# A change to a kernel

A Trainium2 kernel in raw Bass. Each change is traced through the code before it is run; then its result is given, and at the end why.

## The kernel

This version passes the check below. Parts that the changes do not touch are left out, as marked.

~~~python
from contextlib import ExitStack
import concourse.bass as bass
from concourse import mybir
ALU = mybir.AluOpType
ACT = mybir.ActivationFunctionType
F32 = mybir.dt.float32
BF16 = mybir.dt.bfloat16
I32 = mybir.dt.int32
AX = mybir.AxisListType.X
DVE = (mybir.EngineType.DVE,)
PE = (mybir.EngineType.PE,)
SP = (mybir.EngineType.SP,)
P = 128
U = 5
# ... lines 15 to 17 left out
def gps_layer(nc, x, src, dst, edge_weight, gnn_W, gnn_b, Wq, Wk, Wv, Wm, W1, W2, g1, b1, g2, b2,
              gate_w, gate_b, ew1, ew2, ew3, out):
    N, C = x.shape
    KC = C // P
    NT = -(-N // P)
    LAST = N - (NT - 1) * P
    TURNS = NT // U
    E = src.shape[0]
    GE = 25
    EP = N // GE
    NG = E // (EP * GE)
# ... lines 29 to 37 left out
    NE = gate_w.shape[1]
    EH = ew1.shape[2]
    EHC = EH // P
    ETILES = (2 * N + NE * (P - 1)) // P
# ... lines 42 to 53 stand in the diff
        def sem(name):
            return ctx.enter_context(nc.semaphore(name))
        xn = sb("xn", [P, NT, C])
        xnT = sb("xnT", [P, KC, NT * P])
# ... lines 58 to 61 left out
        iota = sb("iota", [P, P])
        iota1 = sb("iota1", [P, P])
        before = sb("before", [P, P])
        after = sb("after", [P, P])
# ... lines 66 to 80 left out
        values = sb("values", [P, U, KC, P + 1])
        KV = sb("KV", [P, KC, P + 1])
        KVd = sb("KVd", [P, KC, P + HPC])
        logits = sb("logits", [P, NT, NE])
        slots = sb("slots", [P, 2, NT], I32)
        slot_parts = sb("slot_parts", [P, 2, 2, NT], I32)
        token = sb("token", [P, NT, 2])
# ... lines 88 to 93 stand in the diff
        epsc = sb("epsc", [P, 1])
# ... lines 95 to 101 stand in the diff
        bin_f = sb("bin_f", [EP, NG * GE])
        piece = sb("piece", [EP, PIECES, NG * GE], BF16)
        in_bin = sb("in_bin", [EP, BINS, GE])
        count = sb("count", [EP, 1 + BINS * GE])
# ... lines 106 to 110 left out
        place_i = sb("place_i", [EP, 3, GE], I32)
# ... lines 112 to 116 left out
        pairs = [sb(f"pairs{h}", [1, 2, STEPS], I32) for h in range(2)]
        gather_i = [sb(f"gather_i{h}", [P, GT], I32) for h in range(2)]
# ... lines 119 to 121 left out
        hot = xn[:, :, :].rearrange("p t c -> p (t c)")[:, 0:STEPS * P].rearrange("p (k c) -> p k c", c=P)
        at = [NT * C]
        def ring(width, slots_=U, start=None):
            if start is not None:
                at[0] = start
            a = arena[:, at[0]:at[0] + slots_ * width].rearrange("p (s c) -> p s c", c=width)
            at[0] += slots_ * width
            return a
        tok = ring(C)
        feat = ring(C)
        neg = ring(C)
        wide = ring(2 * C)
        assert at[0] <= 2 * NT * C
        e_xT = ring(C, 2, 0)
        e_act = ring(EH, 2)
        e_hid = ring(EH, 2)
        e_y = ring(C, 2)
        e_space = xnT[:, :, :].rearrange("p k n -> p (k n)")
        slot_size = 2 * KC * EH + EHC * C
        e_slots = [arena[:, at[0] + s * slot_size:at[0] + (s + 1) * slot_size] for s in range(WS - 1)] + [e_space[:, 0:slot_size]]
        e_w1, e_w2, e_w3 = ([a[:, b:b + n] for a in e_slots]
                            for b, n in ((0, KC * EH), (KC * EH, KC * EH), (2 * KC * EH, EHC * C)))
        assert at[0] + (WS - 1) * slot_size <= 2 * NT * C
        e_x = e_space[:, slot_size:slot_size + WS * C].rearrange("p (s c) -> p s c", c=C)
# ... lines 146 to 151 stand in the diff
        n3 = ring(C)
# ... lines 153 to 161 stand in the diff
            for s in shape:
                n *= s
            a = arena[:, r_at[0]:r_at[0] + n]
            r_at[0] += n
# ... lines 166 to 169 left out
        bank = [psum[:, i * 512:(i + 1) * 512] for i in range(8)]
# ... lines 171 to 176 left out
        edges_loaded, weights_loaded, first_weights, zero_pad = sem("edges_loaded"), sem("weights_loaded"), sem("first_weights"), sem("zero_pad")
        consts_ready, var_ready, std_ready, xn_ready, xn_stored = sem("consts_ready"), sem("var_ready"), sem("std_ready"), sem("xn_ready"), sem("xn_stored")
        x_loaded = [sem(f"x_loaded{i}") for i in range(TURNS)]
        gnn_turned, gnnT_ready = sem("gnn_turned"), sem("gnnT_ready")
        ring_tok, ring_turned, ring_feat, ring_kept = sem("ring_tok"), sem("ring_turned"), sem("ring_feat"), sem("ring_kept")
        ring_kv, ring_v, ring_kexp, ring_k = sem("ring_kv"), sem("ring_v"), sem("ring_kexp"), sem("ring_k")
        kv_summed, kvd_ready = sem("kv_summed"), sem("kvd_ready")
        counts_ready, prefix_ready, record_ready, ordered_ready, list_ready = sem("counts_ready"), sem("prefix_ready"), sem("record_ready"), sem("ordered_ready"), sem("list_ready")
        hot_ready, met, flushed, group_added = sem("hot_ready"), sem("met"), sem("flushed"), sem("group_added")
        gathered = [[sem(f"gathered{h}_{q}") for q in range(GT // GC)] for h in range(2)]
        scaled, places_ready, slot_hot_ready = sem("scaled"), sem("places_ready"), sem("slot_hot_ready")
        x_back, x_base = sem("x_back"), sem("x_base")
        ring_q, ring_qneg, ring_qexp, ring_qelu = sem("ring_q"), sem("ring_qneg"), sem("ring_qexp"), sem("ring_qelu")
        ring_att, ring_msg, ring_msgT, ring_msgT_sb = sem("ring_att"), sem("ring_msg"), sem("ring_msgT"), sem("ring_msgT_sb")
        ring_mm, ring_n1, ring_n1T, ring_n1T_sb = sem("ring_mm"), sem("ring_n1"), sem("ring_n1T"), sem("ring_n1T_sb")
        ring_h, ring_h_sb, ring_h2, ring_h2_read = sem("ring_h"), sem("ring_h_sb"), sem("ring_h2"), sem("ring_h2_read")
        ring_nbr, ring_nbrT, ring_nbrT_sb, ring_gnn, ring_gnn_sb, ring_x1 = sem("ring_nbr"), sem("ring_nbrT"), sem("ring_nbrT_sb"), sem("ring_gnn"), sem("ring_gnn_sb"), sem("ring_x1")
        ring_n3, n3_stored, ring_n3T, ring_n3T_sb, ring_gate, logits_made = sem("ring_n3"), sem("n3_stored"), sem("ring_n3T"), sem("ring_n3T_sb"), sem("ring_gate"), sem("logits_made")
        ring_var = [sem(f"ring_var{n}") for n in range(3)]
        ring_std = [sem(f"ring_std{n}") for n in range(3)]
# ... lines 197 to 209 stand in the diff
            return t + 1
        def tile_of(a, i, j):
            return a[:].rearrange("p (a b) c -> p a b c", b=U)[:, bass.ds(i, 1), j, :].rearrange("p a c -> p (a c)")
        def xnT_of(k, i, j):
            return xnT[:, k, :].rearrange("p (a b c) -> p a b c", b=U, c=P)[:, bass.ds(i, 1), j, :].rearrange("p a c -> p (a c)")
        def edges_of(a, g):
            return a.rearrange("p (g c) -> p g c", c=GE)[:, bass.ds(g, 1), :].rearrange("p g c -> p (g c)")
# ... lines 217 to 221 left out
        def _(sp):
            sp.sem_inc(n3_stored, 16)
            for i in range(TURNS - 1):
                sp.dma_start(xn[:, i * U:(i + 1) * U, :], x_tiles[:, i * U:(i + 1) * U, :]).then_inc(x_loaded[i], 16)
            sp.dma_start(xn[:, NT - U:NT - 1, :], x_tiles[:, NT - U:NT - 1, :]).then_inc(x_loaded[TURNS - 1], 16)
            sp.wait_ge(zero_pad, 1)
            sp.dma_start(xn[0:LAST, NT - 1, :], x[(NT - 1) * P:N, :]).then_inc(x_loaded[TURNS - 1], 16)
            chunks = "(k p) n -> p k n"
            for a, b in ((gnn_raw[:, :, :], gnn_W), (wkv[:, :, 0:C], Wk), (wkv[:, :, C:2 * C], Wv)):
                sp.dma_start(a, b.rearrange(chunks, p=P)).then_inc(first_weights, 16)
            for a, b in ((src_i, src), (dst_i, dst), (wgt[:, :], edge_weight)):
                sp.dma_start(a, b.rearrange("(p c) -> p c", p=EP)).then_inc(edges_loaded, 16)
            loads = [(wq[:, :, :], Wq.rearrange(chunks, p=P)), (wm[:, :, :], Wm.rearrange(chunks, p=P)),
                     (w1[:, :, :], W1.rearrange(chunks, p=P)),
                     (w2[:, :, :], W2.rearrange(chunks, p=P)), (gw[:, :, :], gate_w.rearrange(chunks, p=P)),
                     (g2r[:, :], g2.rearrange("(a c) -> a c", a=1).to_broadcast([P, C])),
                     (bias_row[:, 0, :], b2.rearrange("(a c) -> a c", a=1).to_broadcast([P, C])),
                     (bias_row[:, 1, :], gnn_b.rearrange("(a c) -> a c", a=1).to_broadcast([P, C])),
                     (gate_row[:, :], gate_b.rearrange("(a c) -> a c", a=1).to_broadcast([P, NE]))]
            for a, b in loads:
                sp.dma_start(a, b).then_inc(weights_loaded, 16)
            with nc.allow_non_contiguous_dma(reason="two short columns"):
                for k in range(KC):
                    sp.dma_start(g1c[:, k:k + 1], g1[k * P:(k + 1) * P].rearrange("(p a) -> p a", a=1)).then_inc(weights_loaded, 16)
                    sp.dma_start(b1c[:, k:k + 1], b1[k * P:(k + 1) * P].rearrange("(p a) -> p a", a=1)).then_inc(weights_loaded, 16)
            sp.wait_ge(xn_ready, TURNS)
# ... lines 248 to 253 stand in the diff
                else:
# ... lines 255 to 261 stand in the diff
                for a, tiles, rest in ((x_again, x_tiles, x), (xn_again, xn_tiles, xn_rows)):
                    sp.dma_start(a[:, 0:U - 1, :], tiles[:, i * U:i * U + U - 1, :]).then_inc(x_back, 16)
                    if i < TURNS - 1:
                        sp.dma_start(a[:, U - 1, :], tiles[:, i * U + U - 1, :]).then_inc(x_back, 16)
                    else:
                        sp.dma_start(a[0:LAST, U - 1, :], rest[(NT - 1) * P:N, :]).then_inc(x_back, 16)
                if i >= 1:
                    store_n3(i - 1)
            store_n3(TURNS - 1)
            def e_owner(q, s):
                return nc.values_load(owner[0:1, :].rearrange("p (a b) -> p a b", b=WS)[:, bass.ds(q, 1), s], engines=SP,
                                   min_val=0, max_val=NE - 1,
                                   skip_runtime_bounds_check_because="it is a minimum with NE - 1 of a count")
            def e_load_weights(e, s, kinds):
                for w, b, k in kinds:
                    sp.dma_start(w[s].rearrange("p (k n) -> p k n", k=k),
                                 b.rearrange("e (k p) n -> e p k n", p=P)[bass.ds(e, 1), :, :, :].rearrange("e p k n -> (e p) k n"))\
                        .then_inc(e_weights[s], 16)
            up, down = ((e_w1, ew1, KC), (e_w2, ew2, KC)), ((e_w3, ew3, EHC),)
            sp.wait_ge(slots_ready, 1)
            sp.wait_ge(n3_stored, 16 + 16 * TURNS + 16)
# ... lines 283 to 288 stand in the diff
                    n = q * WS + s
                    e = e_owner(q, s)
                    sp.wait_ge(e_h2, n - WS + 3)
                    sp.nop(nofuse=True)
                    e_load_weights(e, s, up)
# ... lines 294 to 317 stand in the diff
                act.wait_ge(var_ready, i + 1)
                act.activation(x_root[:, 0, own], x_stat[:, own, 7], ACT.Sqrt, bias=epsc[:, 0:1]).then_inc(std_ready, 1)
            def slot_hot(g, part=0, parts=1):
                own = slice(part * GE // parts, (part + 1) * GE // parts)
# ... lines 322 to 324 left out
                for c in range(own.start, own.stop):
                    act.activation(in_slot[:, c, :], iota[0:EP, :], ACT.Abs, bias=place_f[:, 0, c:c + 1])
# ... lines 327 to 330 left out
            def kv_rows(i):
                act.wait_ge(xn_ready, i + 1)
                for j in range(U):
                    act.wait_ge(ring_turned, free(i * U + j))
                    act.activation(tok[:, j, :], xn[:, i * U + j, :], ACT.Copy).then_inc(ring_tok, 1)
            def kv_features(i):
                for j in range(U):
                    t = i * U + j
                    act.wait_ge(ring_turned, ready(t))
                    act.wait_ge(ring_kept, free(t))
                    act.activation(feat[:, j, :], bank[j][:, 0:C], ACT.Copy).then_inc(ring_feat, 1)
# ... lines 342 to 349 left out
            act.activation(gnnT[:, :, :], bank[5][:, :].rearrange("p (k n) -> p k n", k=KC), ACT.Copy).then_inc(gnnT_ready, 1)
            for i in range(TURNS):
                if i + 1 < TURNS:
                    kv_rows(i + 1)
                for j in range(U):
                    act.wait_ge(ring_kv, ready(i * U + j))
# ... lines 356 to 358 left out
                    act.activation(values[:, j, :, 0:P], bank[j][:, C:2 * C].rearrange("p (m c) -> p m c", m=KC), ACT.Copy).then_inc(ring_v, 1)
# ... lines 360 to 387 left out
            act.wait_ge(group_added, NG)
            def q_exp(i, j):
                act.wait_ge(ring_qneg, ready(i * U + j))
                act.nop(nofuse=True)
                act.activation(neg[:, j, :], neg[:, j, :], ACT.Exp).then_inc(ring_qexp, 1)
            def copy_out(i, j, produced, b, to, done):
                act.wait_ge(produced, ready(i * U + j))
                act.nop(nofuse=True)
                act.activation(to, bank[b][:, 0:C], ACT.Copy).then_inc(done, 1)
# ... lines 397 to 402 left out
            def std(n, i, j):
                act.wait_ge(ring_var[n], ready(i * U + j))
                act.nop(nofuse=True)
                act.activation(stat[:, n, j, 8:9], stat[:, n, j, 7:8], ACT.Sqrt, bias=epsc[:, 0:1]).then_inc(ring_std[n], 1)
            def n1_turned(i, j):
                act.wait_ge(ring_n1T, ready(i * U + j))
# ... lines 409 to 413 left out
            def hidden(i, j):
                act.wait_ge(ring_h, ready(i * U + j))
# ... lines 416 to 442 left out
            with act.Fori(1, TURNS) as i:
                dense(i, i - 1)
            for j in range(U + 1):
                if j < U:
                    std(2, TURNS - 1, j)
                if j >= 1:
                    n3_turned(TURNS - 1, j - 1)
            act.wait_ge(logits_neg, 1)
            act.activation(logits[:, :, :], logits[:, :, :], ACT.Exp).then_inc(exp_ready, 1)
            for c in range(2):
                act.wait_ge(etiles_made, c + 1)
                act.activation(numbered[:, c, :, 0, :], in_etile[:, c, :, :], ACT.Copy, scale=token[:, 0, 0:1]).then_inc(row_numbers, 1)
            act.preload_act_table(ACT.Silu)
            with act.Fori(0, ETILES // 2) as i:
                for h in range(2):
                    n = 2 * i + h
                    act.wait_ge(e_h1, n + 3)
# ... lines 460 to 476 stand in the diff
                pool.sem_inc(s, U)
            pool.memset(xn[:, NT - 1, :], 0.0)
            pool.drain().then_inc(zero_pad, 1)
            pool.memset(epsc[:, :], LN_EPS)
            pool.memset(ones[:, :], 1.0)
            pool.memset(zero[:, :], 0.0)
            pool.memset(ident[:, :], 0.0)
            pool.memset(before[:, :], 1.0)
            pool.memset(after[:, :], 1.0)
            pool.memset(valid[:, :], 1.0)
            pool.memset(values[:, :, :, :], 1.0)
# ... lines 488 to 491 left out
            pool.affine_select(out=ident[:, :], in_=ident[:, :], compare_op=ALU.not_equal, fill=1.0, base=0,
                               pattern=[[-1, P]], channel_multiplier=1)
            pool.affine_select(out=before[:, :], in_=before[:, :], compare_op=ALU.is_gt, fill=0.0, base=0,
                               pattern=[[1, P]], channel_multiplier=-1)
            pool.affine_select(out=after[:, :], in_=after[:, :], compare_op=ALU.is_gt, fill=0.0, base=0,
                               pattern=[[-1, P]], channel_multiplier=1)
            pool.affine_select(out=valid[:, NT - 1:NT], in_=valid[:, NT - 1:NT], compare_op=ALU.is_gt, fill=0.0, base=LAST,
                               pattern=[[0, 1]], channel_multiplier=-1)
# ... lines 500 to 506 stand in the diff
                pool.wait_ge(list_ready, g + 1)
                if not first:
                    pool.wait_ge(group_added, g - 1)
                pool.nop(nofuse=True)
                for t in range(GT):
                    pool.indirect_dma_start(rows[h][:, t, :], None, xn_rows,
                                            bass.IndirectOffsetOnAxis(ap=gather_i[h][:, t:t + 1], axis=0)).then_inc(gathered[h][t // GC], 16)
            def keep_features(i):
                for j in range(U):
                    pool.wait_ge(ring_feat, ready(i * U + j))
# ... lines 517 to 521 left out
            with pool.Fori(0, TURNS - 1) as i:
# ... lines 523 to 526 left out
            keep_features(TURNS - 1)
# ... lines 528 to 530 left out
            with pool.Fori(0, (NG - 3) // 2) as i:
# ... lines 532 to 537 left out
            def base(i):
# ... lines 539 to 542 left out
                for j in range(U):
                    pool.tensor_tensor(x_again[:, j, :], x_again[:, j, :], bias_row[:, 0, :], ALU.add)
                pool.drain()
                for j in range(U):
                    pool.tensor_tensor(x_again[:, j, :], x_again[:, j, :], xn_again[:, j, :], ALU.add)
                pool.drain()
                for j in range(U):
                    pool.wait_ge(ring_gnn_sb, ready(i * U + j))
                    pool.nop(nofuse=True)
                    pool.tensor_tensor(x_again[:, j, :], x_again[:, j, :], nbr[:, j, :], ALU.add).then_inc(x_base, 1)
                pool.drain()
            pool.wait_ge(group_added, NG)
            with pool.Fori(0, TURNS) as i:
                base(i)
            for c in range(2):
                pool.wait_ge(etiles_made, c + 1)
                pool.tensor_tensor(numbered[:, c, :, 1, :], in_etile[:, c, :, :],
                                   token[:, :, 1].unsqueeze(2).to_broadcast([P, NT, ETILES]), ALU.mult).then_inc(tile_numbers, 1)
            def e_gather(s):
                pool.indirect_dma_start(e_x[:, s, :], None, n3_rows, bass.IndirectOffsetOnAxis(ap=e_at[:, s:s + 1], axis=0))\
                    .then_inc(e_rows[s], 16)
            pool.wait_ge(tokens_ready, 1)
            pool.wait_ge(n3_stored, 16 + 16 * TURNS + 16)
            pool.tensor_copy(e_at[:, :], token_of[:, 0:WS])
# ... lines 567 to 603 stand in the diff
                      ring_nbrT, ring_gnn, ring_n3T):
                pe.sem_inc(s, U)
            for s in (e_turned, e_h1, e_h2, e_out):
                pe.sem_inc(s, 2)
# ... lines 608 to 632 left out
            def kv_turn(i):
                for j in range(U):
                    pe.wait_ge(ring_tok, ready(i * U + j))
# ... lines 636 to 640 left out
            for i in range(TURNS):
# ... lines 642 to 648 left out
                for j in range(U):
                    pe.wait_ge(ring_feat, ready(i * U + j))
# ... lines 651 to 659 left out
                for j in range(U):
                    t = i * U + j
                    pe.wait_ge(ring_k, ready(t))
                    tokens = P if t < NT - 1 else LAST
# ... lines 664 to 705 left out
            pe.wait_ge(group_added, NG)
            def query(i, j):
                pe.wait_ge(ring_h2_read, free(i * U + j))
                pe.wait_ge(ring_kept, ready(i * U + j))
# ... lines 710 to 715 left out
            def turn_nbr(i, j):
                pe.wait_ge(ring_nbr, ready(i * U + j))
                pe.nop(nofuse=True)
                turn(j, nbr, 5 + j % 2).then_inc(ring_nbrT, 1)
            def project_nbr(i, j):
                pe.wait_ge(ring_nbrT_sb, ready(i * U + j))
# ... lines 722 to 727 left out
            def attend(i, j):
                pe.wait_ge(ring_qelu, ready(i * U + j))
# ... lines 730 to 734 left out
            def turn_msg(i, j):
                pe.wait_ge(ring_msg, ready(i * U + j))
                pe.nop(nofuse=True)
                turn(j, tok).then_inc(ring_msgT, 1)
            def merge(i, j):
                pe.wait_ge(ring_msgT_sb, ready(i * U + j))
                pe.nop(nofuse=True)
                project(j, wm, C).then_inc(ring_mm, 1)
            def turn_n1(i, j):
                pe.wait_ge(ring_n1, ready(i * U + j))
                pe.nop(nofuse=True)
                turn(j, tok).then_inc(ring_n1T, 1)
            def hidden(i, j):
                pe.wait_ge(ring_n1T_sb, ready(i * U + j))
# ... lines 749 to 755 left out
            def hidden_down(i, j):
                pe.wait_ge(ring_h_sb, ready(i * U + j))
# ... lines 758 to 762 left out
            def turn_n3(i, j):
                pe.wait_ge(ring_n3, ready(i * U + j))
                pe.nop(nofuse=True)
                turn(j, n3, 5 + j % 2).then_inc(ring_n3T, 1)
            def gate(i, j):
                pe.wait_ge(ring_n3T_sb, ready(i * U + j))
# ... lines 769 to 801 left out
            with pe.Fori(1, TURNS) as i:
                dense(i, i - 1)
            for step, j in ((turn_n3, 0), (turn_n3, 1), (gate, 0), (turn_n3, 2), (gate, 1), (turn_n3, 3), (gate, 2),
                            (turn_n3, 4), (gate, 3), (gate, 4)):
                step(TURNS - 1, j)
# ... lines 807 to 809 left out
            for c in range(2):
                for s in (places_made, row_numbers, tile_numbers):
                    pe.wait_ge(s, c + 1)
                for t in range(NT):
                    tokens = P if t < NT - 1 else LAST
                    last = pe.matmul(bank[6][:, 0:2 * ETILES], in_place[0:tokens, c, t, :],
# ... lines 816 to 821 stand in the diff
                pe.wait_ge(e_feat, n + 1)
                pe.nop(nofuse=True)
                for k in range(KC):
                    last = pe.transpose(bank[4 + h][:, k * P:(k + 1) * P], e_x[:, s, k * P:(k + 1) * P], ident[:, :])
# ... lines 826 to 838 left out
            def e_down(n, s):
                h = s % 2
                pe.wait_ge(e_hidden, n + 3)
                pe.wait_ge(e_out_sb, n + 1)
# ... lines 843 to 850 left out
            with pe.Fori(0, ETILES // WS - 1) as q:
                for s in range(WS):
                    e_up(q * WS + s + 1, q + (s + 1) // WS, (s + 1) % WS)
                    e_turn(q * WS + s + 2, q + (s + 2) // WS, (s + 2) % WS)
                    e_down(q * WS + s, s)
            q = ETILES // WS - 1
            for s in range(WS):
                if s + 1 < WS:
                    e_up(q * WS + s + 1, q, s + 1)
                if s + 2 < WS:
                    e_turn(q * WS + s + 2, q, s + 2)
                e_down(q * WS + s, s)
        @block.vector
        def _(dve):
# ... lines 865 to 871 stand in the diff
            for i in range(TURNS + 1):
                if i < TURNS:
                    dve.wait_ge(x_loaded[i], 16 if i < TURNS - 1 else 32)
                    for t in range(i * U, (i + 1) * U):
                        dve.bn_stats(x_stat[:, t, 0:6], xn[:, t, :])
# ... lines 877 to 880 left out
                if i >= 1:
# ... lines 882 to 885 left out
                    for t in range((i - 1) * U, i * U):
                        last = dve.tensor_scalar(xn[:, t, :], xn[:, t, :], x_stat[:, t, 6:7], x_root[:, 1, t:t + 1],
                                                 ALU.subtract, ALU.mult)
                    last.then_inc(xn_ready, 1)
            def count_bins(g):
                dve.tensor_tensor(in_bin[:, :, :], edges_of(bin_f[:, :], g).unsqueeze(1).to_broadcast([EP, BINS, GE]),
                                  iota[0:EP, 0:BINS].unsqueeze(2).to_broadcast([EP, BINS, GE]), ALU.is_equal)
                dve.drain()
                flat = in_bin[:, :, :].rearrange("p b c -> p (b c)")
                dve.tensor_tensor_scan(count[:, 1:1 + BINS * GE], flat, flat, 0.0, ALU.add, ALU.max).then_inc(counts_ready, 1)
            def find_places(g):
# ... lines 897 to 912 left out
                dve.tensor_scalar(place_f[:, 0, :], place_i[:, 2, :], -1.0, None, ALU.mult).then_inc(places_ready, 1)
# ... lines 914 to 943 left out
            def make_hot(h):
                for s in range(STEPS // SU):
                    own = slice(s * SU, (s + 1) * SU)
                    dve.tensor_tensor(hot[:, own, :], iota1[:, :].unsqueeze(1).to_broadcast([P, SU, P]),
                                      node[h][:, own].unsqueeze(2).to_broadcast([P, SU, P]), ALU.is_equal).then_inc(hot_ready, 1)
# ... lines 949 to 968 left out
            def keys(i):
                for j in range(U):
                    dve.wait_ge(ring_kexp, ready(i * U + j))
                    dve.scalar_tensor_tensor(wide[:, j, 0:C], bank[j][:, 0:C], 0.0, neg[:, j, :], ALU.max, ALU.add).then_inc(ring_k, 1)
# ... lines 973 to 999 left out
            dve.wait_ge(kv_summed, TURNS)
# ... lines 1001 to 1011 left out
            dve.wait_ge(ring_tok, ready(NT - 1))
# ... lines 1013 to 1019 left out
            def queries(i):
                for j in range(U + 2):
                    if j < U:
                        dve.wait_ge(ring_q, ready(i * U + j))
                        dve.nop(nofuse=True)
                        dve.tensor_scalar(neg[:, j, :], bank[j][:, 0:C], 0.0, None, ALU.min).then_inc(ring_qneg, 1)
                    if j >= 2:
                        t = j - 2
                        dve.wait_ge(ring_qexp, ready(i * U + t))
                        dve.nop(nofuse=True)
                        dve.scalar_tensor_tensor(wide[:, t, 0:C], bank[t][:, 0:C], 0.0, neg[:, t, :], ALU.max, ALU.add).then_inc(ring_qelu, 1)
            def messages(i):
                for j in range(U + 2):
# ... lines 1033 to 1046 left out
                    if j < U:
                        dve.wait_ge(ring_att, ready(i * U + j))
# ... lines 1049 to 1053 left out
            def layer_norm(n, i, produced, source, result):
                for j in range(U + 2):
                    if j < U:
                        if produced is not None:
                            dve.wait_ge(produced, ready(i * U + j))
                            dve.nop(nofuse=True)
                        dve.bn_stats(stat[:, n, j, 0:6], source(j))
                    if 1 <= j < U + 1:
                        dve.wait_ge(ring_std[n], ready(i * U + j - 1))
# ... lines 1063 to 1079 left out
            def residual(i):
                def result(j):
# ... lines 1082 to 1085 left out
                    if j >= 2:
# ... lines 1087 to 1089 left out
                        dve.scalar_tensor_tensor(tile_of(xn, i, t), tok[:, t, :], stat[:, 1, t, 9:10], x_again[:, t, :], ALU.mult, ALU.add)\
                            .then_inc(ring_x1, 1)
                return result
            def last_norm_and_gate(i):
# ... lines 1094 to 1097 left out
                x1 = lambda j: tile_of(xn, i, j)
# ... lines 1099 to 1101 left out
                dve.tensor_tensor(logits[:, :, :].rearrange("p (a b) e -> p a b e", b=U)[:, bass.ds(i, 1), :, :]
                                  .rearrange("p a b e -> p (a b) e"),
                                  bank[7][:, 0:U * NE].rearrange("p (b e) -> p b e", b=U),
                                  gate_row[:, :].unsqueeze(1).to_broadcast([P, U, NE]), ALU.add).then_inc(logits_made, 1)
# ... lines 1106 to 1128 left out
            dve.tensor_tensor(logits[:, :, :], logits[:, :, :], wide_of(top), ALU.subtract).then_inc(logits_neg, 1)
            dve.wait_ge(exp_ready, 1)
            dve.tensor_reduce(total, logits[:, :, :], AX, ALU.add)
# ... lines 1132 to 1134 left out
            dve.tensor_tensor(logits[:, :, :], logits[:, :, :], wide_of(total), ALU.mult)
            dve.drain()
            for c, chosen in ((0, hot1), (1, hot2)):
                dve.tensor_reduce(gates[:, c, :], logits[:, :, :], AX, ALU.max)
                dve.drain()
                dve.tensor_tensor(cand, logits[:, :, :], wide_of(gates[:, c, :]), ALU.not_equal)
                dve.drain()
                dve.scalar_tensor_tensor(cand, cand, float(NE), iota_e, ALU.mult, ALU.add)
# ... lines 1143 to 1147 left out
                if c == 0:
                    dve.scalar_tensor_tensor(logits[:, :, :], hot1, -2.0, logits[:, :, :], ALU.mult, ALU.add)
                    dve.drain()
            dve.tensor_tensor(total, gates[:, 0, :], gates[:, 1, :], ALU.add)
            dve.drain()
            dve.reciprocal(total, total)
# ... lines 1154 to 1159 stand in the diff
            dve.tensor_tensor(cand, hot1, hot2, ALU.add)
            dve.drain()
            dve.tensor_tensor(taken, cand.rearrange(by_expert), valid[:, :].unsqueeze(1).to_broadcast([P, NE, NT]), ALU.mult)
            dve.memset(run[:, 0:1], 0.0)
            dve.drain()
            flat = taken.rearrange("p e t -> p (e t)")
            dve.tensor_tensor_scan(run[:, 1:1 + NE * NT], flat, flat, 0.0, ALU.add, ALU.max)
# ... lines 1167 to 1169 left out
            dve.tensor_tensor(tiny[:, 0, 0:NE], end, begin, ALU.subtract).then_inc(choice_counts, 1)
            dve.wait_ge(choice_prefix, 1)
            tiles_i = routing(NE, dt=I32)
            dve.tensor_scalar(tiles_i, bank[7][:, 32:32 + NE], float(P - 1), None, ALU.add)
# ... lines 1174 to 1178 left out
            dve.tensor_tensor_scan(tiny[:, 2, 0:NE], tiny[:, 1, 0:NE], tiny[:, 1, 0:NE], 0.0, ALU.add, ALU.max)
            dve.drain()
            dve.tensor_tensor(tiny[:, 3, 0:NE], tiny[:, 2, 0:NE], tiny[:, 1, 0:NE], ALU.subtract)
            dve.drain()
            dve.scalar_tensor_tensor(tiny[:, 3, 0:NE], tiny[:, 3, 0:NE], float(P), begin, ALU.mult, ALU.subtract)
# ... lines 1184 to 1187 left out
            dve.tensor_tensor(spot, spot, tiny[:, 3, 0:NE].unsqueeze(2).to_broadcast([P, NE, NT]), ALU.add)
            dve.drain()
            for c, chosen in ((0, hot1), (1, hot2)):
                dve.tensor_tensor(taken, spot, chosen.rearrange(by_expert), ALU.mult)
                dve.drain()
                dve.tensor_reduce(first, taken.rearrange("p e t -> p t e"), AX, ALU.add)
                dve.drain()
                dve.tensor_copy(slots[:, c, :], first)
                dve.drain()
            over = routing(ETILES, NE)
            dve.tensor_tensor(over[0:1], tiny[0:1, 2, 0:NE].unsqueeze(1).to_broadcast([1, ETILES, NE]),
                              iota[0:1, 0:ETILES].unsqueeze(2).to_broadcast([1, ETILES, NE]), ALU.is_le)
            dve.drain()
            last_of = routing(ETILES)
            dve.tensor_reduce(last_of[0:1], over[0:1], AX, ALU.add)
            dve.drain()
            dve.tensor_scalar(last_of[0:1], last_of[0:1], float(NE - 1), None, ALU.min)
# ... lines 1205 to 1207 left out
            dve.tensor_scalar(slot_parts[:, 0, :, :], slots[:, :, :], P - 1, None, ALU.bitwise_and)
            dve.tensor_scalar(slot_parts[:, 1, :, :], slots[:, :, :], 7, None, ALU.arith_shift_right)
            dve.drain()
            for part, to, n, done in ((1, in_etile, ETILES, etiles_made), (0, in_place, P, places_made)):
# ... lines 1212 to 1224 stand in the diff
                dve.nop(nofuse=True)
                dve.tensor_copy(e_xT[:, h, :], bank[4 + h][:, 0:C]).then_inc(e_feat, 1)
            def e_gated(n, h):
                dve.wait_ge(e_silu, n + 3)
                dve.wait_ge(e_h2, n + 3)
                dve.wait_ge(e_out, n + 1)
                dve.nop(nofuse=True)
                dve.tensor_tensor(e_hid[:, h, :], bank[2 + h][:, :], e_act[:, h, :], ALU.mult).then_inc(e_hidden, 1)
# ... lines 1233 to 1241 stand in the diff
            for h in range(2):
                e_gated(h + 1, 1 - h)
                e_feature(h + 2, h)
                e_result(h, None, h)
            with dve.Fori(1, ETILES // 2 - 1) as i:
                for h in range(2):
                    e_gated(2 * i + h + 1, 1 - h)
                    e_feature(2 * i + h + 2, h)
                    e_result(2 * i + h, i, h)
# ... lines 1251 to 1272 stand in the diff
_OUTS = [((3125, 256), 'float32')]
def kernel(**inputs):
    import numpy as _np
    import concourse.bacc as _bacc
# ... lines 1277 to 1280 left out
    for name in _INS:
        a = _np.ascontiguousarray(inputs[name])
        arrays[f"in_{name}_dram"] = a
        args.append(nc.dram_tensor(f"in_{name}_dram", a.shape, _mybir.dt.from_np(a.dtype), kind="ExternalInput").ap())
    for i, (shape, dtype) in enumerate(_OUTS):
        dt = _mybir.dt.from_np(_np.dtype(dtype))
        args.append(nc.dram_tensor(f"out_{i}_dram", shape, dt, kind="ExternalOutput").ap())
# ... lines 1288 to 1290 left out
~~~

## The check

Each version is built for the chip and then run in the instruction-level simulator with its race detector on. The run must end, and the outputs must be finite and agree with the reference within bounds. A version can fail by a data race, a semaphore race, a deadlock, NaN or inf, wrong values, a read of memory that it has not written, or a refusal by the build. The simulator fills memory that was never written with NaN and refuses most reads of bytes that still belong to an earlier tile. The race detector takes semaphore waits and drains, with what follows from them, as order. Queue order serves between TensorE's matmuls and transposes, except in the row-tile case below; on another engine it does not order a compute instruction's write after an earlier compute instruction's read, whatever the distance. It also counts as data races, when nothing orders them, two engines on one PSUM bank and 32-partition quadrant, reads included; two matmuls from different row tiles of one tiling mode into one bank and quadrant; and two Pool instructions in which different Q7 cores both read or both write the same 16 partitions, the cores being counted from each operand's start partition. A wait on an engine's compute instruction covers its earlier compute instructions. Most reads of SBUF or PSUM bytes last written under another tensor's name are refused, padding included.

## Change 1, to the kernel above

~~~diff
--- before.py
+++ after.py
@@ -42,12 +42,11 @@
     HD = C // HEADS
     HPC = P // HD
     WS = 4
-    DT = 6
     assert NT == U * TURNS and EP * GE * NG == E and STEPS % SU == 0 and ETILES % WS == 0
-    assert NG % 2 == 1 and (NT - 1) % DT == 0
+    assert NG % 2 == 1
     xn_rows = nc.dram_tensor("xn_rows", [N, C], F32).ap()
     n3_rows = nc.dram_tensor("n3_rows", [N, C], F32).ap()
-    expert_rows = nc.dram_tensor("expert_rows", [ETILES * P, C], F32).ap()
+    sum_rows = nc.dram_tensor("sum_rows", [N + P, C], F32).ap()
     with ExitStack() as ctx:
         def sb(name, shape, dt=F32):
             return ctx.enter_context(nc.sbuf_tensor(name, shape, dt))
@@ -88,6 +87,8 @@
         token_tile = sb("token_tile", [P, ETILES])
         token_of = sb("token_of", [P, ETILES], I32)
         e_at = sb("e_at", [P, WS], I32)
+        back_to = sb("back_to", [P, 2], I32)
+        spare_row = sb("spare_row", [P, 1])
         gates = sb("gates", [P, 2, NT])
         owner = sb("owner", [1, ETILES], I32)
         tiny = sb("tiny", [P, 8, 32])
@@ -95,7 +96,6 @@
         x_stat = sb("x_stat", [P, NT, 8])
         x_root = sb("x_root", [P, 2, NT])
         stat = sb("stat", [P, 3, U, 10])
-        s_at = sb("s_at", [P, DT, 2], I32)
         edge_i = sb("edge_i", [EP, 3, NG * GE], I32)
         src_i, dst_i, part_i = edge_i[:, 0, :], edge_i[:, 1, :], edge_i[:, 2, :]
         wgt = sb("wgt", [EP, NG * GE])
@@ -146,6 +146,12 @@
         in_place = agg[:, :, :].rearrange("p t c -> p (t c)")[:, 0:NT * P].bitcast(BF16).rearrange("p (a t s) -> p a t s", a=2, s=P)
         in_etile = e_space[:, 0:NT * ETILES].bitcast(BF16).rearrange("p (a t n) -> p a t n", a=2, n=ETILES)
         numbered = e_space[:, NT * ETILES:3 * NT * ETILES].bitcast(BF16).rearrange("p (a t b n) -> p a t b n", a=2, b=2, n=ETILES)
+        spare = values[:, :, :, :].rearrange("p u k c -> p (u k c)")
+        back_at = spare[:, 0:ETILES].bitcast(I32)
+        unused, slot_gate = spare[:, ETILES:2 * ETILES], spare[:, 2 * ETILES:3 * ETILES]
+        gate_rest = spare[:, 3 * ETILES:3 * ETILES + 2 * NT].rearrange("p (a t) -> p a t", a=2)
+        gate_piece = spare[:, 3 * ETILES + 2 * NT:3 * ETILES + 5 * NT].bitcast(BF16).rearrange("p (a n t) -> p a n t", a=2, n=3)
+        gated = xn[:, :, :].rearrange("p t c -> p (t c)")[:, 0:3 * NT * ETILES].bitcast(BF16).rearrange("p (a t b n) -> p a t b n", a=2, b=3, n=ETILES)
         x_again = ring(C, U, 0)
         nbr = ring(C)
         xn_again = ring(C)
@@ -153,9 +159,6 @@
         nbrT = ring(C, 2)
         n3T = ring(C, 2)
         assert at[0] <= NT * C
-        c_y1 = ring(C, DT, 0)
-        c_y2 = ring(C, DT)
-        c_out = ring(C, DT)
         r_at = [0]
         def routing(*shape, dt=F32):
             n = 1
@@ -197,13 +200,12 @@
         logits_neg, exp_ready, choice_counts, choice_prefix, slots_ready = sem("logits_neg"), sem("exp_ready"), sem("choice_counts"), sem("choice_prefix"), sem("slots_ready")
         etiles_made, row_numbers, tile_numbers = sem("etiles_made"), sem("row_numbers"), sem("tile_numbers")
         places_made, tokens_summed, tokens_ready = sem("places_made"), sem("tokens_summed"), sem("tokens_ready")
-        s_copied = sem("s_copied")
         e_weights = [sem(f"e_weights{s}") for s in range(WS)]
         e_rows = [sem(f"e_rows{s}") for s in range(WS)]
         e_turned, e_feat, e_h1, e_h2, e_silu, e_hidden, e_out, e_out_sb = (
             sem("e_turned"), sem("e_feat"), sem("e_h1"), sem("e_h2"), sem("e_silu"), sem("e_hidden"), sem("e_out"), sem("e_out_sb"))
-        e_stored = [sem("e_stored0"), sem("e_stored1")]
-        y_gathered, y_summed, y_stored = [sem(f"y_gathered{n}") for n in range(DT)], sem("y_summed"), [sem(f"y_stored{n}") for n in range(DT)]
+        e_added = sem("e_added")
+        x1_stored, gates_made, gates_summed, gates_ready, out_written = sem("x1_stored"), sem("gates_made"), sem("gates_summed"), sem("gates_ready"), sem("out_written")
         def ready(t):
             return t + 1 + U
         def free(t):
@@ -248,6 +250,12 @@
             sp.dma_start(xn_rows[0:(NT - 1) * P, :].rearrange("(t p) c -> p t c", p=P), xn[:, 0:NT - 1, :]).then_inc(xn_stored, 16)
             sp.dma_start(xn_rows[(NT - 1) * P:N, :], xn[0:LAST, NT - 1, :]).then_inc(xn_stored, 16)
             def store_n3(i):
+                sp.wait_ge(ring_x1, ready(i * U + U - 1))
+                if i < TURNS - 1:
+                    sp.dma_start(sum_tiles[:, i * U:(i + 1) * U, :], xn[:, i * U:(i + 1) * U, :]).then_inc(x1_stored, 16)
+                else:
+                    sp.dma_start(sum_tiles[:, i * U:NT - 1, :], xn[:, i * U:NT - 1, :]).then_inc(x1_stored, 16)
+                    sp.dma_start(sum_rows[(NT - 1) * P:N, :], xn[0:LAST, NT - 1, :]).then_inc(x1_stored, 16)
                 sp.wait_ge(ring_n3, ready(i * U + U - 1))
                 if i < TURNS - 1:
                     sp.dma_start(n3_tiles[:, i * U:(i + 1) * U, :], n3[:, :, :]).then_inc(n3_stored, 16)
@@ -255,7 +263,7 @@
                     sp.dma_start(n3_tiles[:, i * U:NT - 1, :], n3[:, 0:U - 1, :]).then_inc(n3_stored, 16)
                     sp.dma_start(n3_rows[(NT - 1) * P:N, :], n3[0:LAST, U - 1, :]).then_inc(n3_stored, 16)
             sp.wait_ge(group_added, NG)
-            xn_tiles, n3_tiles = (a[0:(NT - 1) * P, :].rearrange("(t p) c -> p t c", p=P) for a in (xn_rows, n3_rows))
+            xn_tiles, n3_tiles, sum_tiles = (a[0:(NT - 1) * P, :].rearrange("(t p) c -> p t c", p=P) for a in (xn_rows, n3_rows, sum_rows))
             for i in range(TURNS):
                 if i >= 1:
                     sp.wait_ge(ring_x1, ready(i * U - 1))
@@ -283,6 +291,7 @@
             for s in range(WS):
                 if s == WS - 1:
                     sp.wait_ge(tokens_ready, 1)
+                    sp.wait_ge(gates_made, 6)
                 e_load_weights(e_owner(0, s), s, up + down)
             with sp.Fori(1, ETILES // WS) as q:
                 for s in range(WS):
@@ -294,24 +303,20 @@
                     sp.wait_ge(e_out, n - WS + 3)
                     sp.nop(nofuse=True)
                     e_load_weights(e, s, down)
-            with sp.Fori(0, (NT - 1) // DT) as i:
-                for n in range(DT):
-                    sp.wait_ge(y_summed, i * DT + n + 1 + DT)
-                    sp.nop(nofuse=True)
-                    sp.dma_start(out[0:(NT - 1) * P, :].rearrange("(a b p) c -> a b p c", b=DT, p=P)[bass.ds(i, 1), n, :, :]
-                                 .rearrange("a p c -> (a p) c"), c_out[:, n, :]).then_inc(y_stored[n], 16)
-            sp.wait_ge(y_summed, NT + DT)
-            sp.dma_start(out[(NT - 1) * P:N, :], c_out[0:LAST, 0, :]).then_inc(y_stored[0], 16)
-            for n in range(DT):
-                sp.wait_ge(y_stored[n], 16 + 16 * (NT - 1) // DT + (16 if n == 0 else 0))
+            body = (NT - 1) * P
+            rest = "n c -> (n c)"
+            sp.wait_ge(e_added, 16 * ETILES)
+            sp.dma_start(out[0:body, :].rearrange("(p t) c -> p (t c)", p=P),
+                         sum_rows[0:body, :].rearrange("(p t) c -> p (t c)", p=P)).then_inc(out_written, 16)
+            sp.dma_start(out[body:N, :].rearrange(rest).rearrange("(a b) -> a b", a=16),
+                         sum_rows[body:N, :].rearrange(rest).rearrange("(a b) -> a b", a=16)).then_inc(out_written, 16)
+            sp.wait_ge(out_written, 32)
         @block.scalar
         def _(act):
             for s in (ring_tok, ring_feat, ring_v, ring_kexp, ring_qexp, ring_msgT_sb, ring_n1T_sb,
                       ring_h_sb, ring_nbrT_sb, ring_gnn_sb, ring_n3T_sb, *ring_std):
                 act.sem_inc(s, U)
             act.sem_inc(e_silu, 2)
-            for n in range(DT):
-                act.sem_inc(y_stored[n], 16)
             act.wait_ge(consts_ready, 1)
             def x_roots(i):
                 own = slice(i * U, (i + 1) * U)
@@ -460,17 +465,6 @@
                     act.wait_ge(e_hidden, n + 1)
                     act.nop(nofuse=True)
                     act.activation(e_act[:, h, :], bank[h][:, :], ACT.Silu).then_inc(e_silu, 1)
-            def at_slots(n, tile):
-                act.activation(s_at[:, n, :], tile, ACT.Copy).then_inc(s_copied, 1)
-            for n in range(DT):
-                at_slots(n, slots[:, :, n])
-            with act.Fori(1, (NT - 1) // DT) as i:
-                for n in range(DT):
-                    act.wait_ge(y_gathered[n], 32 * i)
-                    act.nop(nofuse=True)
-                    at_slots(n, slots[:, :, 0:NT - 1].rearrange("p c (a b) -> p c a b", b=DT)[:, :, bass.ds(i, 1), n].rearrange("p c a -> p (c a)"))
-            act.wait_ge(y_gathered[0], 32 * (NT - 1) // DT)
-            at_slots(0, slots[:, :, NT - 1])
         @block.gpsimd
         def _(pool):
             for s in (ring_kept, ring_nbr):
@@ -500,7 +494,8 @@
             pool.iota(iota1[:, :], [[1, P]], base=1, channel_multiplier=0, allow_small_or_imprecise_dtypes=True)
             pool.iota(iota[:, :], [[1, P]], base=0, channel_multiplier=0, allow_small_or_imprecise_dtypes=True)
             pool.iota(token[:, :, 0], [[0, NT]], base=0, channel_multiplier=1, allow_small_or_imprecise_dtypes=True)
-            pool.iota(token[:, :, 1], [[1, NT]], base=0, channel_multiplier=0, allow_small_or_imprecise_dtypes=True)
+            pool.iota(token[:, :, 1], [[1, NT]], base=1, channel_multiplier=0, allow_small_or_imprecise_dtypes=True)
+            pool.iota(spare_row[:, :], [[0, 1]], base=N + P, channel_multiplier=1, allow_small_or_imprecise_dtypes=True)
             pool.iota(boundary[:, :], [[P, STEPS]], base=0, channel_multiplier=-P, allow_small_or_imprecise_dtypes=True)
             pool.drain().then_inc(consts_ready, 1)
             def gather(g, h, first):
@@ -567,37 +562,32 @@
             pool.drain()
             for s in range(WS):
                 e_gather(s)
-            def e_store(q, s):
+            pool.wait_ge(x1_stored, 16 * TURNS + 16)
+            pool.wait_ge(gates_ready, 1)
+            def e_add(q, s):
                 h = s % 2
+                if not isinstance(q, int) or q + s > 0:
+                    pool.wait_ge(e_added, 16 * WS * q + 16 * s)
+                    pool.nop(nofuse=True)
+                pool.tensor_copy(back_to[:, h:h + 1], back_at[:, :].rearrange("p (a b) -> p a b", b=WS)[:, bass.ds(q, 1), s])
+                pool.drain()
                 pool.wait_ge(e_out_sb, q * WS + s + 3)
                 pool.nop(nofuse=True)
-                pool.dma_start(expert_rows.rearrange("(a b p) c -> a b p c", b=WS, p=P)[bass.ds(q, 1), s, :, :]
-                               .rearrange("a p c -> (a p) c"), e_y[:, h, :]).then_inc(e_stored[h], 16)
-            with pool.Fori(0, ETILES // WS - 1) as q:
+                pool.indirect_dma_start(sum_rows, bass.IndirectOffsetOnAxis(ap=back_to[:, h:h + 1], axis=0), e_y[:, h, :], None,
+                                        compute_op=ALU.add).then_inc(e_added, 16)
+            def e_next(q):
                 for s in range(WS):
                     pool.wait_ge(e_turned, q * WS + s + 3)
                     pool.nop(nofuse=True)
                     pool.tensor_copy(e_at[:, s:s + 1], token_of[:, :].rearrange("p (a b) -> p a b", b=WS)[:, bass.ds(q + 1, 1), s])
                     pool.drain()
                     e_gather(s)
-                    e_store(q, s)
+                    e_add(q, s)
+            e_next(0)
+            with pool.Fori(1, ETILES // WS - 1) as q:
+                e_next(q)
             for s in range(WS):
-                e_store(ETILES // WS - 1, s)
-            def collect(n, rows_n):
-                for c, y in ((0, c_y1), (1, c_y2)):
-                    pool.indirect_dma_start(y[0:rows_n, n, :], None, expert_rows,
-                                            bass.IndirectOffsetOnAxis(ap=s_at[0:rows_n, n, c:c + 1], axis=0)).then_inc(y_gathered[n], 16)
-            for h in range(2):
-                pool.wait_ge(e_stored[h], 16 * ETILES // 2)
-            with pool.Fori(0, (NT - 1) // DT) as i:
-                for n in range(DT):
-                    pool.wait_ge(s_copied, i * DT + n + 1)
-                    pool.wait_ge(y_summed, i * DT + n + 1)
-                    pool.nop(nofuse=True)
-                    collect(n, P)
-            pool.wait_ge(s_copied, NT)
-            pool.wait_ge(y_summed, NT)
-            collect(0, LAST)
+                e_add(ETILES // WS - 1, s)
         @block.tensor
         def _(pe):
             for s in (ring_turned, ring_kv, ring_q, ring_att, ring_msgT, ring_mm, ring_n1T, ring_h, ring_h2,
@@ -816,6 +806,14 @@
                                      numbered[0:tokens, c, t, :, :].rearrange("p b n -> p (b n)"),
                                      start=(c == 0 and t == 0), stop=(c == 1 and t == NT - 1))
             last.then_inc(tokens_summed, 1)
+            for c in range(2):
+                pe.wait_ge(gates_made, 3 * c + 3)
+                for t in range(NT):
+                    tokens = P if t < NT - 1 else LAST
+                    last = pe.matmul(bank[7][:, 64:64 + 3 * ETILES], in_place[0:tokens, c, t, :],
+                                     gated[0:tokens, c, t, :, :].rearrange("p b n -> p (b n)"),
+                                     start=(c == 0 and t == 0), stop=(c == 1 and t == NT - 1))
+            last.then_inc(gates_summed, 1)
             def e_turn(n, q, s):
                 h = s % 2
                 pe.wait_ge(e_rows[s], 16 * q + 16)
@@ -865,7 +863,6 @@
             for s in (ring_k, ring_qneg, ring_qelu, ring_msg, ring_n1, ring_h2_read, ring_x1, ring_n3, *ring_var):
                 dve.sem_inc(s, U)
             dve.sem_inc(logits_made, 1)
-            dve.sem_inc(y_summed, DT)
             dve.sem_inc(flushed, BANKS)
             for s in (e_feat, e_hidden, e_out_sb):
                 dve.sem_inc(s, 2)
@@ -1154,6 +1151,14 @@
             dve.drain()
             for c in range(2):
                 dve.tensor_tensor(gates[:, c, :], gates[:, c, :], total, ALU.mult)
+            dve.drain()
+            dve.tensor_copy(gate_rest[:, :, :], gates[:, :, :])
+            for n in range(3):
+                dve.drain()
+                dve.tensor_copy(gate_piece[:, :, n, :], gate_rest[:, :, :])
+                if n < 2:
+                    dve.drain()
+                    dve.tensor_tensor(gate_rest[:, :, :], gate_rest[:, :, :], gate_piece[:, :, n, :], ALU.subtract)
             taken = routing(NE, NT)
             run = routing(1 + NE * NT)
             by_expert = "p t e -> p e t"
@@ -1212,13 +1217,31 @@
                 for c in range(2):
                     dve.tensor_tensor(to[:, c, :, :], slot_parts[:, part, c, :].unsqueeze(2).to_broadcast([P, NT, n]),
                                       iota[:, 0:n].unsqueeze(1).to_broadcast([P, NT, n]), ALU.is_equal).then_inc(done, 1)
+            def gated_slots(c):
+                for n in range(3):
+                    dve.tensor_tensor(gated[:, c, :, n, :], in_etile[:, c, :, :],
+                                      gate_piece[:, c, n, :].unsqueeze(2).to_broadcast([P, NT, ETILES]), ALU.mult).then_inc(gates_made, 1)
+            dve.wait_ge(x1_stored, 16 * TURNS + 16)
+            dve.drain()
+            gated_slots(0)
             dve.wait_ge(tokens_summed, 1)
-            dve.tensor_copy(token_tile[:, :], bank[6][:, ETILES:2 * ETILES])
-            dve.drain()
-            dve.scalar_tensor_tensor(token_of[:, :], token_tile[:, :], float(P), bank[6][:, 0:ETILES], ALU.mult, ALU.add)
+            dve.tensor_scalar(token_tile[:, :], bank[6][:, ETILES:2 * ETILES], -1.0, None, ALU.add)
+            dve.drain()
+            dve.scalar_tensor_tensor(token_tile[:, :], token_tile[:, :], float(P), bank[6][:, 0:ETILES], ALU.mult, ALU.add)
+            dve.drain()
+            dve.tensor_scalar(token_of[:, :], token_tile[:, :], 0.0, None, ALU.max)
             dve.drain().then_inc(tokens_ready, 1)
-            def dense_of(a, i, n):
-                return a[:, 0:NT - 1, :].rearrange("p (a b) c -> p a b c", b=DT)[:, bass.ds(i, 1), n, :].rearrange("p a c -> p (a c)")
+            gated_slots(1)
+            dve.tensor_scalar(unused[:, :], token_tile[:, :], 0.0, None, ALU.is_lt)
+            dve.drain()
+            dve.scalar_tensor_tensor(back_at[:, :], unused[:, :], spare_row[:, 0:1], token_tile[:, :], ALU.mult, ALU.add)
+            dve.wait_ge(gates_summed, 1)
+            summed = bank[7][:, 64:64 + 3 * ETILES].rearrange("p (b n) -> p b n", b=3)
+            dve.tensor_copy(slot_gate[:, :], summed[:, 2, :])
+            for n in (1, 0):
+                dve.drain()
+                dve.tensor_tensor(slot_gate[:, :], summed[:, n, :], slot_gate[:, :], ALU.add)
+            dve.drain().then_inc(gates_ready, 1)
             def e_feature(n, h):
                 dve.wait_ge(e_turned, n + 3)
                 dve.wait_ge(e_h2, n + 1)
@@ -1233,9 +1256,11 @@
             def e_result(n, n_half, h):
                 dve.wait_ge(e_out, n + 3)
                 if n_half is not None:
-                    dve.wait_ge(e_stored[h], 16 * n_half)
+                    dve.wait_ge(e_added, 32 * n_half + 16 * h - 16)
                 dve.nop(nofuse=True)
-                dve.tensor_copy(e_y[:, h, :], bank[6 + h][:, 0:C]).then_inc(e_out_sb, 1)
+                gate_of = (slot_gate[:, n:n + 1] if isinstance(n, int) else
+                           slot_gate[:, :].rearrange("p (a b) -> p a b", b=2)[:, bass.ds(n_half, 1), h])
+                dve.tensor_scalar(e_y[:, h, :], bank[6 + h][:, 0:C], gate_of, None, ALU.mult).then_inc(e_out_sb, 1)
             e_feature(0, 0)
             e_gated(0, 0)
             e_feature(1, 1)
@@ -1251,22 +1276,6 @@
             e_gated(ETILES - 1, 1)
             e_result(ETILES - 2, ETILES // 2 - 1, 0)
             e_result(ETILES - 1, ETILES // 2 - 1, 1)
-            def combine(n, rows_n, x1, g_1, g_2):
-                dve.scalar_tensor_tensor(c_out[0:rows_n, n, :], c_y1[0:rows_n, n, :], g_1, x1, ALU.mult, ALU.add)
-                dve.drain()
-                dve.scalar_tensor_tensor(c_out[0:rows_n, n, :], c_y2[0:rows_n, n, :], g_2, c_out[0:rows_n, n, :], ALU.mult, ALU.add)\
-                    .then_inc(y_summed, 1)
-            def gate_of(c, i, n):
-                return gates[:, c, 0:NT - 1].rearrange("p (a b) -> p a b", b=DT)[:, bass.ds(i, 1), n]
-            with dve.Fori(0, (NT - 1) // DT) as i:
-                for n in range(DT):
-                    dve.wait_ge(y_gathered[n], 32 * i + 32)
-                    dve.wait_ge(y_stored[n], 16 * i + 16)
-                    dve.nop(nofuse=True)
-                    combine(n, P, dense_of(xn, i, n), gate_of(0, i, n), gate_of(1, i, n))
-            dve.wait_ge(y_gathered[0], 32 * ((NT - 1) // DT) + 32)
-            dve.wait_ge(y_stored[0], 16 * (NT - 1) // DT + 16)
-            combine(0, LAST, xn[0:LAST, NT - 1, :], gates[0:LAST, 0, NT - 1:NT], gates[0:LAST, 1, NT - 1:NT])
 _INS = ['x', 'src', 'dst', 'edge_weight', 'L0_gnn_W', 'L0_gnn_b', 'L0_mix_Wq', 'L0_mix_Wk', 'L0_mix_Wv', 'L0_mix_Wm',
         'L0_mix_W1', 'L0_mix_W2', 'L0_mix_g1', 'L0_mix_b1', 'L0_mix_g2', 'L0_mix_b2', 'L0_ffn_gate_w', 'L0_ffn_gate_b',
         'L0_ffn_w1', 'L0_ffn_w2', 'L0_ffn_w3']
~~~

### Trace

**1. Hunks in order.**
- DT and `expert_rows` go; `sum_rows` [N+P, C] in DRAM arrives.
- `back_to` [P,2] I32 and `spare_row` [P,1] arrive; `s_at` goes.
- Views of `values` (`back_at`, `unused`, `slot_gate`, `gate_rest`, `gate_piece`) and of `xn` (`gated`) arrive; the `c_*` rings go.
- Semaphores `e_added`, `x1_stored`, `gates_made`, `gates_summed`, `gates_ready`, `out_written` replace the combine ones.
- SP: `store_n3` also stores x1; a `gates_made` wait is added; the tail copies `sum_rows` to `out`.
- ACT loses `at_slots`; Pool gets a token base of 1, `spare_row` and `e_add`.
- PE gets a second sum into bank 7, columns 64 up.
- DVE gets gate pieces, `gated_slots`, `back_at`, `slot_gate` and a scaled `e_result`; `combine` goes.

**2. Sizes.** N=3125 and C=256 from `_OUTS`; NT=25, LAST=53, TURNS=5. NE is set by inputs not shown; for NE=8, ETILES=(6250+1016)//128=56. `values` holds 5·2·129=1290 words; the views end at 3·56+125=293. `gated` needs 3·25·56=4200 of the 6400 words in `xn`, and 8400 bf16 equals 2·25·3·56. Bank 7 ends at 64+168=232 of 512. New SBUF is 12 bytes per partition against 48 removed. The shapes fit.

**3. x1 store.** `sp.wait_ge(ring_x1, ready(i * U + U - 1))` precedes each store. Turns 0 to 3 add 16 each and the last adds 32, so 96 = `16 * TURNS + 16`. Can `gated` overwrite x1 too early? DVE runs `dve.wait_ge(x1_stored, 16 * TURNS + 16)`, then a drain, before `gated_slots(0)`. The full total means every store landed, and DVE's own x1 reads are drained.

**4. Gate pieces.** `gate_rest` is written after a drain. Each trip drains before the bf16 copy, and again before the subtraction. The third copy is settled by later drains before `gated_slots`. Three bf16 pieces cover an fp32 gate well. The views lie inside `values`, last used by the KV sums, for which DVE ran `dve.wait_ge(kv_summed, TURNS)`.

**5. PE sum.** `pe.wait_ge(gates_made, 3 * c + 3)` asks for 3, then 6; DVE makes three per call. Does this form a cycle? `gated_slots(1)` follows `dve.wait_ge(tokens_summed, 1)`, which PE signals before the new loop, so PE waits on nothing behind itself. Both operands are bf16 over the same partitions, `0:tokens`.

Bank 7 was read by DVE for the choice prefix, earlier on DVE than the `gates_made` increments. DVE's bank 6 reads run while PE works in bank 7. Later `e_down` waits `e_hidden`, which DVE raises only after reading `summed`. No bank is shared at once.

**6. `in_etile` and weight slot 3.** That slot is `e_space[:, 0:slot_size]`, which covers `in_etile`. The added `sp.wait_ge(gates_made, 6)` follows all six reads by `gated_slots`; `tokens_ready` already covers the `numbered` reads.

**7. Token numbers.** With base 1, a used slot sums to t+1, and subtracting 1 gives t. An unused slot gives 0−1=−1, so `token_tile` is −128. `token_of` clamps that to 0. `back_at` is `spare_row` − 128 = (N+P+p) − 128 = N+p. The greatest index is 3252, inside 3253 rows. All values are exact in fp32. Drains stand between each dependent pair, and each DVE instruction takes one PSUM tensor.

**8. Duplicates within one add.** The Trainium skill's DMA page warns that repeated destination indices in one accumulating scatter lose addends. A slot tile belongs to one expert, a token's two choices differ, and unused slots take N+p, distinct by partition. No repeat arises.

**9. Ordering of adds.** Add n first waits `e_added` at 16n: n=1 waits 16, n=4 (q=1, s=0) waits 64, n=55 waits 880. Only n=0 skips it. Each earlier add has therefore landed before `back_to[h]` is rewritten and before the next read-modify-write. No later increment can exist while the wait is pending, so partial counts cannot satisfy it.

**10. `e_y` reuse.** `e_result` n=2·n_half+h waits 32·n_half+16h−16 = 16(n−1), meaning add n−2 is finished. For n=2 that is 16, for n=55 it is 864. n=0 and n=1 have no earlier add.

**11. Progress.** Pool issues four gathers, then waits for x1 and the gates; neither producer needs an add. In `e_next`, gather n+4 precedes add n, and add n needs result n and the earlier adds. The loops cover tiles 0–3, 4–51 and 52–55. SP's tail waits 16·56=896 and copies 24 rows per partition, then 13568=16·848 elements. No cycle appears.

**12. `slot_gate` operand.** An integer n gives a [P,1] slice; a loop value gives `bass.ds(n_half, 1), h`, also [P,1]. It is an fp32 scalar from SBUF beside one PSUM input, which is legal on VectorE. Apart from the `e_stored` wait, which the `e_added` wait replaces, the removed DVE and ACT waits belonged to buffers that are also gone.

**13. Contents of `sum_rows` before the adds.** Who writes rows N to N+127? `sum_tiles` covers rows 0 to 3071, and `sum_rows[(NT - 1) * P:N, :]` covers 3072 to 3124. The tensor is new, so the diff prints every access to it. No line stores rows 3125 to 3252.

**14. Does an add reach those rows?** For NE=8 there are 56·128=7168 slots and 6250 assignments, so 918 slots are unused and each gets index N+p. The call uses `compute_op=ALU.add`, and the same DMA page states that an accumulate reads its destination and writes it later. So the first add on a tile with an unused slot reads DRAM bytes that nothing wrote, which the simulator holds as NaN.

**15. Does something hide it?** An unused slot's gate sum is 0, so the addend is zero, but NaN plus 0 stays NaN in the spare row. The final copies read only rows 0 to 3124, so the output is not contaminated. The remaining doubt is whether the simulator counts an accumulate's implicit destination read. The Trainium skill does not say how that is checked; the check's wording does make a read of unwritten memory a failure.

**16. Forecast.** Synchronisation, banks, shapes and arithmetic close on printed lines. The one fault found is the accumulate into unwritten spare rows, certain on every schedule for these sizes. It is forecast to be refused as a read of unwritten memory, with NaN as the close alternative. If the destination read is not examined, the version should pass, since no output row depends on a spare row.

Verdict before the run: it reads memory that it has not written, or goes out of bounds (chance of passing: 45 in 100).

### Result

The version passed the check.

## Why change 1 passed

A near version failed with a data race:

~~~text
RaceCondition: Single-core race (core 0)
READ(values) without proper synchronization with prior op WRITE(values) which is DVE instruction #1492, but this READ is only synchronized with DVE instructions through #1490.
Prior Instruction I-12769 : DVE TensorScalarPtr out=[dt.int32@values_set:[[1290, 128], [1, 64]]] in=[dt.float32@values_set+64:[[1290, 128], [1, 64]], dt.float32@spare_row_set:[[1, 128], [1, 1]], dt.float32@token_tile_set:[[64, 128], [1, 64]]] op0=AluOpType.mult reverse0=False op1=AluOpType.add reverse1=False apply_transpose=False is_tensor_scalar_addr=False is_scalar_tensor_tensor=True is_tensor_tensor_scan=False negate_second_output=False 
[cut]
~~~

From that version to this one (the hunks that bear on the fault; 5 others are left out):

~~~diff
--- before.py
+++ after.py
@@ -565,8 +564,10 @@
                 e_gather(s)
             pool.wait_ge(x1_stored, 16 * TURNS + 16)
+            pool.wait_ge(gates_ready, 1)
             def e_add(q, s):
                 h = s % 2
-                pool.wait_ge(e_added, 16 * WS * q + 16 * s + 16)
-                pool.nop(nofuse=True)
+                if not isinstance(q, int) or q + s > 0:
+                    pool.wait_ge(e_added, 16 * WS * q + 16 * s)
+                    pool.nop(nofuse=True)
                 pool.tensor_copy(back_to[:, h:h + 1], back_at[:, :].rearrange("p (a b) -> p a b", b=WS)[:, bass.ds(q, 1), s])
                 pool.drain()
@@ -1238,5 +1242,5 @@
                 dve.drain()
                 dve.tensor_tensor(slot_gate[:, :], summed[:, n, :], slot_gate[:, :], ALU.add)
-            dve.drain()
+            dve.drain().then_inc(gates_ready, 1)
             def e_feature(n, h):
                 dve.wait_ge(e_turned, n + 3)
~~~

The riskiest new access is Pool's first `tensor_copy` of `back_at` into `back_to`. DVE writes `back_at` after `tokens_ready`, so that wait cannot cover it. `pool.wait_ge(e_out_sb, ...)` comes only after the copy. The passing version waits `pool.wait_ge(gates_ready, 1)` before any `e_add`, and DVE raises it by `dve.drain().then_inc(gates_ready, 1)`, after the `back_at` write. The drain settles DVE's earlier compute instructions, and the wait on its increment passes that on to Pool (the check takes waits and drains, with what follows from them, as order).

The near version lacked both. The message's write is DVE instruction #1492, I-12769: it multiplies by `spare_row`, adds `token_tile` and writes `values_set` as int32, which is `back_at`. The reader is cut off, but the only read of `back_at` in the printed code is Pool's copy. Cover only through #1490 fits the chain by which PE's `e_turned` follows its wait for `gates_made` 6, stopping before the `unused` and `back_at` writes (likely).

The rest holds: each add waits for the full total of earlier adds, as the Trainium skill's DMA page requires of accumulating DMAs, and `e_result` waits 16(n−1) before reusing `e_y`. The unwritten spare rows never reach `out`, since SP copies only rows below N.

On a chip. No chip run of this version is shown, and a pass in the simulator leaves that open.

The trace in hindsight. Steps 13 to 16 turned the accumulate into unwritten rows N to N+127 into a forecast of a failing read of unwritten memory. It was assumed that the simulator fails a run for a DMA accumulate's own destination read; the run passed, so that did not fail it, by what mechanism is not shown. Step 15 had the fact that keeps the output clean: the copies to `out` take only rows 0 to 3124. The passing version still has those accumulates, harmless to the output.

No step asked what orders Pool's read of `back_at` after DVE's write. Step 7 checked its values, and step 11 used "waits for x1 and the gates" only to look for cycles. Following `back_at` to `gates_ready` would have closed it.

The example NE=8 and ETILES=56 is also wrong: the message's 64-wide operands give ETILES=64, hence NE=16. Then `gated` takes 4800 of 6400 words, bank 7 ends at column 256, 1942 slots are unused, and SP's tail waits 1024. Every conclusion on space and waits survives.

To carry over. When a change lets Pool read a table that DVE builds, find the wait before the first read whose increment follows the table's last write; an earlier ready signal from the same engine does not cover it. Before treating an accumulate into unwritten float32 DRAM scratch rows, as here, as fatal, check whether any output reads them.
